# A change to a kernel

A Trainium2 kernel in raw Bass. Each change is traced through the code before it is run; then its result is given, and at the end why.

## The inputs

The reference program's inputs, by name, type and shape:

~~~text
x: float32 [16, 256, 128]
ctx_768: float32 [16, 64, 96]
L0_attn_Wq: float32 [128, 128]
L0_attn_bq: float32 [128]
L0_attn_Wk: float32 [128, 128]
L0_attn_bk: float32 [128]
L0_attn_Wv: float32 [128, 128]
L0_attn_bv: float32 [128]
L0_attn_Wo: float32 [128, 128]
L0_attn_bo: float32 [128]
L0_xattn_Wq: float32 [128, 128]
L0_xattn_bq: float32 [128]
L0_xattn_Wk: float32 [96, 128]
L0_xattn_bk: float32 [128]
L0_xattn_Wv: float32 [96, 128]
L0_xattn_bv: float32 [128]
L0_xattn_W1: float32 [128, 256]
L0_xattn_b1: float32 [256]
L0_xattn_W2: float32 [256, 128]
L0_xattn_b2: float32 [128]
L0_ffn_router_w: float32 [16, 128]
L0_ffn_gate_up_w: float32 [16, 128, 256]
L0_ffn_down_w: float32 [16, 128, 128]
L0_ffn_shared_gate_w: float32 [256, 128]
L0_ffn_shared_up_w: float32 [256, 128]
L0_ffn_shared_down_w: float32 [128, 256]
~~~

## The kernel

This version passes the check below. Parts that the changes do not touch are left out, as marked.

~~~python
import numpy as np
import concourse.bass as bass
from concourse import mybir
from contextlib import ExitStack
F32 = mybir.dt.float32
BF16 = mybir.dt.bfloat16
I32 = mybir.dt.int32
U32 = mybir.dt.uint32
ACT = mybir.ActivationFunctionType
ALU = mybir.AluOpType
AX = mybir.AxisListType
B, S, E = 16, 256, 128
# ... lines 13 to 18 left out
NE, TOPK, ED, SD = 16, 2, 128, 256
CAP = B * S + 128
TILES = B * S * TOPK // 128 + NE
ROWS = B * S * TOPK
SLOT = E + 16
RING = 8
# ... lines 25 to 59 left out
def at_least(eng, sem, value):
    if not isinstance(value, int) or value > 0:
        eng.wait_ge(sem, value)
def decoder(nc, t, out, phases="ABC"):
    ctx = ExitStack()
    with ctx:
# ... lines 66 to 78 left out
        e_ = Sems("expert_")
        h_ = Sems("shared_")
        g_ = Sems("gather_")
        X = sb("x_rows", [128, NT, E])
        constants = sb("constants", list(t["constants"].shape))
        held, at = {}, 0
# ... lines 85 to 87 left out
        ident, same_head, outside, head_of_row = (held[n] for n in ("ident", "same_head", "outside", "head_of_row"))
# ... lines 89 to 105 left out
        x3T = sb("x3T", [128, B * S])
        wgu = sb("wgu", [E, NE, 2 * ED])
        ck32 = x3T[:, 0:2 * B * M].rearrange("p (b a k) -> p b a k", a=2, k=M)
        ckres = x3T[:, 2 * B * M:4 * B * M].rearrange("p (b a k) -> p b a k", a=2, k=M)
        ckpart = wgu[:, 0:12, :].rearrange("p e h -> p (e h)").bitcast(BF16).rearrange("p (i b a k) -> p i b a k", i=3, a=2, k=M)
# ... lines 111 to 147 left out
        shT = sb("shT", [128, 6, 128])
        wd = kbd[0][:, :, :, :, :].rearrange("p j n a k -> p (j n a k)").bitcast(F32).rearrange("p (e c) -> p e c", c=E)
# ... lines 150 to 170 left out
        tile_of = sb("tile_of", [128, 4])
        tails = sb("tails", [1, NE], I32)
        tile_row = sb("tile_row", [1, 2, 128], I32)
        gate = sb("gate", [128, NT * TOPK])
        xt = [sb(f"xt{i}", [128, SLOT]) for i in range(RING)]
        xtT = [sb(f"xtT{i}", [E, 128]) for i in range(2)]
        sg = [sb(f"sg{i}", [128, ED]) for i in range(2)]
        eh = [sb(f"eh{i}", [128, ED]) for i in range(2)]
        ehT = [sb(f"ehT{i}", [ED, 128]) for i in range(2)]
        ey = [sb(f"ey{i}", [128, E]) for i in range(4)]
        sgs = probs[:, 0:4, :].rearrange("p (c i) n -> p c (i n)", c=2)
        shs = probs[:, 4:8, :].rearrange("p (c i) n -> p c (i n)", c=2)
        ring_space = [qs[0][:, :, :].rearrange("p j q -> p (j q)"), qs[1][:, :, :].rearrange("p j q -> p (j q)"),
                      kbd[1][:, :, :, :, :].rearrange("p j n a k -> p (j n a k)")]
        yrow = [ring_space[min(i // 2, 2)][:, 1024 * (i - 2 * min(i // 2, 2)):1024 * (i - 2 * min(i // 2, 2)) + 1024].bitcast(F32)
                .rearrange("p (k c) -> p k c", c=E) for i in range(RING)]
        CV_BANKS = (2, 3, 6, 7)
# ... lines 188 to 193 stand in the diff
        def loop2(eng, body, n):
            for k in (0, 1):
                body(k, 0, k)
            with eng.Fori(1, n // 2 - 1) as i:
                for k in (0, 1):
# ... lines 199 to 205 stand in the diff
                    if not isinstance(k, int) or 0 <= k - lag < n:
# ... lines 207 to 225 stand in the diff
            with eng.Fori(alone // 2, B // 2 - 1) as i:
                body(2 * i, 0, True, True)
                body(2 * i + 1, 1, True, True)
            body(B - 2, 0, True, False)
            body(B - 1, 1, False, False)
        def numbers(eng, where, most):
            return nc.values_load_multi_w_load_instructions(where, engines=[eng.engine], min_val=0, max_val=most,
                                                            skip_runtime_bounds_check_because="the plan keeps them in range")[1]
        CROSS = "B" in phases
        def routed(b):
            return "C" in phases and (not isinstance(b, int) or 0 <= b < B)
        def wait_apart(eng, *waits):
            held = [(sem, v if isinstance(v, int) else eng.to_reg(v)) for sem, v in waits]
            eng.wait_ge(w_("began"), 1)
            for sem, v in held:
                at_least(eng, sem, v)
# ... lines 242 to 244 left out
        def _(sp):
            def load(dst, src, sem="weights", **how):
                sp.dma_start(dst, src, **how).then_inc(w_(sem), 16)
# ... lines 248 to 276 left out
            def regroup(s, b, p, keys):
                at = 0 if keys else S * p
                at_least(sp, s("pair"), 4 * (b - 1))
                for k in range(3):
                    sp.wait_ge(s("part"), 3 * b + k + 1)
                    for i in range(NP):
                        if Q_PART[i] == k:
                            sp.dma_start(qs[p][16 * i:16 * i + 16, :, :], part[:, k, at:at + S]).then_inc(s("got"), 16)
                        if keys and K_PART[i] == k:
                            sp.dma_start(kbd[p][16 * i:16 * i + 16].rearrange("r j n a k -> r j (n a k)"),
                                         part[:, k, S:3 * S]).then_inc(s("got"), 16)
                    if k == 0 and not keys:
                        sp.dma_start(ckbd[p][0:KROWS, :, :, :].rearrange("r j a k -> r j (a k)"),
                                     ck_scr[:, :, :, bass.ds(2 * M * b, 2 * M)].rearrange("i r j n -> (i r) j n")).then_inc(s("got"), 16)
                        at_least(sp, s("od"), b - 1)
                        sp.dma_start(cvbd[p][:, :, :], cvbd_all[:, bass.ds(b, 1), :, :].squeeze(1)).then_inc(s("got"), 16)
                wait_apart(sp, (s("got"), GOT[keys] * b + GOT[keys]))
            regroup(s_, 0, 0, True)
            sp.wait_ge(w_("ckpart"), 3)
            for i, k in enumerate(K_PART):
                sp.dma_start(ck_scr[i].rearrange("r j n -> (r j) n"), ckpart[:, k].rearrange("p b a k -> p (b a k)")).then_inc(w_("ck_put"), 16)
            sp.wait_ge(w_("ck_put"), 16 * NP)
            load(wgu[:, :, :], t["L0_ffn_gate_up_w"].rearrange("e c h -> c e h"), "experts")
            loop(sp, lambda b, p, one, two: one and regroup(s_, b + 1, 1 - p, True))
            if "B" in phases:
                sp.wait_ge(w_("cv"), 8)
                regroup(c_, 0, 0, False)
                sp.wait_ge(w_("set"), 5)
                for e in range(NE):
                    sp.dma_start(xs[NE * CAP + 128 * e:NE * CAP + 128 * (e + 1), :], zero_rows[:, NE + e:NE + e + SLOT]).then_inc(e_("zeros"), 16)
                sp.wait_ge(s_("pair"), 4 * B)
                load(wd, t["L0_ffn_down_w"].rearrange("e c h -> c e h"), "experts")
                loop(sp, lambda b, p, one, two: one and regroup(c_, b + 1, 1 - p, False))
            ov = out.rearrange("b (u p) c -> p (b u) c", p=128)
            if "C" not in phases:
                sp.wait_ge((c_ if "B" in phases else s_)("x_new"), B)
                sp.dma_start(ov, X[:, :, :]).then_inc(w_("stored"), 16)
                sp.wait_ge(w_("stored"), 16)
                return
            sp.wait_ge(r_("tails"), 1)
            with sp.Fori(0, NE // 4) as i:
                for q, end in enumerate(numbers(sp, tails[0:1, bass.ds(4 * i, 4)], NE * CAP - 128)):
                    sp.dma_start(xs[bass.ds(end, 128), :], zero_rows[:, bass.ds(4 * i + q, SLOT)]).then_inc(e_("zeros"), 16)
            sp.wait_ge(e_("zeros"), 16 * 2 * NE)
            sp.wait_ge(r_("sent"), 64 * B)
# ... lines 322 to 336 stand in the diff
                             ys[512 * b:512 * (b + 1), :].rearrange("(u p k) c -> p u (k c)", p=128, k=TOPK)).then_inc(got, 16)
            for q in range(4):
                sp.wait_ge(e_(f"out{q}"), 16 * (TILES // 4))
            for b in range(RING):
                rows_back(b)
            for b in range(B):
                sp.wait_ge(g_("x_out"), b + 1)
                if b + RING < B:
                    rows_back(b + RING)
                sp.dma_start(ov[:, 2 * b:2 * b + 2, :], X[:, 2 * b:2 * b + 2, :]).then_inc(w_("stored"), 16)
            sp.wait_ge(w_("stored"), 16 * B)
        @block.gpsimd
        def _(pool):
            g = nc.gpsimd
            def rstd_of(s, b, mv=mv, veps=veps, rstd=rstd):
                wait_apart(pool, (s("aggr"), 2 * b + 2), (s("norm"), 2 * b))
                g.tensor_scalar(veps[:, :], mv[:, :, 1], EPS, None, ALU.add).then_inc(s("veps"), 1)
# ... lines 354 to 364 left out
            g.tensor_copy(identb[:, :], ident).then_inc(w_("ordered"), 1)
            g.memset(cvbd_all[:, :, :, :], 0.0).then_inc(w_("zeroed"), 1)
            g.memset(ck32, 0.0).then_inc(w_("zeroed"), 1)
            def add_bias(s, b, bias):
                pool.wait_ge(s("norm"), 2 * b + 2)
                g.tensor_tensor(X[:, bass.ds(2 * b, 2), :], X[:, bass.ds(2 * b, 2), :],
                                bias.unsqueeze(1).to_broadcast([128, 2, E]), ALU.add).then_inc(s("x_biased"), 1)
            def self_start(b, p):
                wait_apart(pool, (s_("xnT"), b + 1), (s_("vtok_ps"), b))
                for first, step, n, to in RUNS:
                    last = g.tensor_copy(xg[:, :, to:to + n],
                                         xnT[:, first:first + step * (n - 1) + 1:step].unsqueeze(1).to_broadcast([128, H, n]))
                last.then_inc(s_("xg"), 1)
                pool.wait_ge(s_("qk32"), 4 * b + 4)
                for dst, of in ((kg, k32), (qg, qkz)):
                    for first, step, n, to in RUNS:
                        src = of[p][:, first:first + step * (n - 1) + 1:step]
                        last = g.tensor_tensor(dst[p][:, :, to:to + n], src.unsqueeze(1).to_broadcast([128, H, n]),
                                               head_of_row[:, :].unsqueeze(2).to_broadcast([128, H, n]), ALU.mult)
                    last.then_inc(s_("kgqg"), 1)
            def self_body(b, p, one, two):
# ... lines 386 to 394 left out
                g.tensor_tensor(v, v, outside[:, :].unsqueeze(2).to_broadcast([128, NB, BLOCK]), ALU.mult).then_inc(s_("gmasked"), 1)
                wait_apart(pool, (s_("gq_rcp"), b + 1))
                g.tensor_scalar(pgq[:, :], pgq[:, :], gstat[:, 3:4], None, ALU.mult).then_inc(s_("gq_norm"), 1)
# ... lines 398 to 418 left out
            if "B" in phases:
                def route_slots(b, p):
                    pool.wait_ge(r_("counts"), b + 1)
                    g.tensor_tensor(rowpos[:, :, :], counts[:, 0:2, :],
                                    used[p][:, :].unsqueeze(1).to_broadcast([128, 2, NE]), ALU.add).then_inc(r_("rowpos"), 1)
                    g.tensor_tensor(used[1 - p][:, :], counts[:, 2, :], used[p][:, :], ALU.add).then_inc(r_("rowpos"), 1)
                    wait_apart(pool, (r_("rowpos"), 2 * b + 2), (r_("onehot"), 2 * b + 2))
                    for u in range(2):
                        g.tensor_tensor(picked[:, u, :, :], onehot[:, bass.ds(2 * b + u, 1), :, :].squeeze(1),
                                        rowpos[:, u, :].unsqueeze(1).to_broadcast([128, TOPK, NE]), ALU.mult).then_inc(r_("picked"), 1)
                    pool.wait_ge(r_("picked"), 2 * b + 2)
                    cells = picked[:, :, :, :].rearrange("p u k e -> p (u k) e")
                    for i, n in enumerate((8, 4, 2, 1)):
                        to = cells[:, :, 0:n] if n > 1 else slots[:, :].unsqueeze(2)
                        g.tensor_tensor(to, cells[:, :, 0:n], cells[:, :, n:2 * n], ALU.add).then_inc(r_("slotf"), 1)
# ... lines 434 to 437 left out
                    g.tensor_copy(xn3[p][:, :, :, E:E + 1].rearrange("p u k o -> p (u k) o").bitcast(I32),
                                  row_of[:, bass.ds(4 * b, 4)].unsqueeze(2)).then_inc(r_("named"), 1)
# ... lines 440 to 460 left out
            if "C" in phases:
                def rows_out(k, i, p):
                    wait_apart(pool, (e_("y"), k + 1))
                    pool.indirect_dma_start(ys, bass.IndirectOffsetOnAxis(xt[p][:, E:E + 1].bitcast(I32), 0),
                                            ey[p % 4][:, :], None).then_inc(e_(f"out{p % 4}"), 16)
                skewed(pool, [(rows_out, 0)], TILES)
        @block.vector
        def _(dve):
            v = nc.vector
            def context_biases():
                dve.wait_ge(w_("setup_ps"), 2)
                v.tensor_tensor(bo_[:, :], MISC[:, 0:E], rows[:, 0, :], ALU.add).then_inc(w_("bo_"), 1)
                v.tensor_tensor(cb1_[:, :], MISC[:, E:E + 2], cols[:, 6:8], ALU.add).then_inc(w_("bo_"), 1)
# ... lines 474 to 482 left out
            def stats(s, b, arrived, st=st, mv=mv):
                arrived(b)
                for u in range(2):
                    v.bn_stats(st[:, u, :], X[:, bass.ds(2 * b + u, 1), :].squeeze(1)).then_inc(s("stats"), 1)
# ... lines 487 to 489 left out
            def normalise(s, b):
                dve.wait_ge(s("rstd"), b + 1)
                at_least(dve, s("xT_ps"), b)
                for u in range(2):
                    v.tensor_scalar(xn[:, u, :], X[:, bass.ds(2 * b + u, 1), :].squeeze(1), mv[:, u, 0:1], rstd[:, u:u + 1],
                                    ALU.subtract, ALU.mult).then_inc(s("norm"), 1)
            def split_rest(s, b, p, n, at=0):
                r = res[:, 0:n]
                dve.wait_ge(s("part"), 3 * b + 1)
                v.tensor_tensor(r, qkz[p][:, 0:n], part[:, 0, at:at + n], ALU.subtract).then_inc(s("res"), 1)
                dve.wait_ge(s("res"), b + 1)
                v.tensor_copy(part[:, 1, at:at + n], r).then_inc(s("part"), 1)
                dve.wait_ge(s("part"), 3 * b + 2)
                v.tensor_tensor(part[:, 2, at:at + n], r, part[:, 1, at:at + n], ALU.subtract).then_inc(s("part"), 1)
            def row_max(s, b, u, half):
                use = 4 * b + 2 * u + half
                dve.wait_ge(s("scores"), use + 1)
                bank = P1[half]
# ... lines 508 to 520 left out
            def attended(s, b):
# ... lines 522 to 524 left out
                v.tensor_tensor(attT[:, :], OD[:, 0:S], rden[:, :], ALU.mult).then_inc(s("attT"), 1)
# ... lines 526 to 530 left out
            def self_vg(b, p):
                dve.wait_ge(s_("vtok_ps"), b + 1)
                v.tensor_tensor(vg[p][:, :], A1[:, 2 * E:3 * E], same_head[:, :], ALU.mult).then_inc(s_("vg"), 1)
            def self_end(b):
# ... lines 535 to 537 left out
                v.tensor_tensor(xb, OD[:, 0:2 * E].rearrange("p (u c) -> p u c", u=2), xb, ALU.add).then_inc(s_("x_new"), 1)
            def cross_arrived(b):
                dve.wait_ge(s_("x_new"), b + 1)
            def self_body(b, p, one, two):
# ... lines 542 to 554 left out
                v.tensor_reduce(gstat[:, 0:1], MISC[:, 0:S], AX.X, ALU.max, negate=True).then_inc(s_("gq_bias"), 1)
                dve.wait_ge(s_("gq_bias"), 2 * b + 1)
                v.tensor_scalar(gstat[:, 1:2], gstat[:, 0:1], SCALE, None, ALU.mult).then_inc(s_("gq_bias"), 1)
# ... lines 558 to 574 left out
                elif CROSS:
                    dve.wait_ge(s_("xT_ps"), B)
# ... lines 577 to 579 left out
                v.tensor_tensor(gtmp[:, :, :], MISC[:, 0:128].rearrange("p (h g) -> p h g", g=NGLOB),
                                same_head[:, ::D].unsqueeze(2).to_broadcast([128, H, NGLOB]), ALU.mult).then_inc(s_("gtmp"), 1)
# ... lines 582 to 609 left out
            if "B" in phases:
                def cross_end(b):
                    dve.wait_ge(c_("y_ps"), b + 1)
                    dve.wait_ge(c_("x_biased"), b + 1)
                    xb = X[:, bass.ds(2 * b, 2), :]
                    v.tensor_tensor(xb, OD[:, 0:2 * E].rearrange("p (u c) -> p u c", u=2), xb, ALU.add).then_inc(c_("x_new"), 1)
                number = experts[:, 0:NE]
                def route_normalise(b, p):
                    dve.wait_ge(r_("rstd"), b + 1)
                    at_least(dve, r_("sent"), 64 * (b - 1))
                    if isinstance(b, int) and b == 0:
                        dve.wait_ge(w_("set"), 7)
                    for u in range(2):
                        v.tensor_scalar(xn3[p][:, u, 0, 0:E], X[:, bass.ds(2 * b + u, 1), :].squeeze(1), mv3[:, u, 0:1],
                                        rstd3[:, u:u + 1], ALU.subtract, ALU.mult).then_inc(r_("norm"), 1)
                def route_pick(b):
# ... lines 626 to 631 left out
                    v.tensor_copy(topv[:, bass.ds(2 * b, 2), :], top8[:, :, 0:TOPK])
# ... lines 633 to 635 left out
                    for u in range(2):
                        v.tensor_tensor(onehot[:, bass.ds(2 * b + u, 1), :, :].squeeze(1), number.unsqueeze(1).to_broadcast([128, TOPK, NE]),
                                        topf[:, u, :].unsqueeze(2).to_broadcast([128, TOPK, NE]), ALU.is_equal).then_inc(r_("onehot"), 1)
                    dve.wait_ge(r_("onehot"), 2 * b + 2)
                    oh = onehot[:, bass.ds(2 * b, 2), :, :]
                    v.tensor_tensor(both[:, :, :], oh[:, :, 0, :], oh[:, :, 1, :], ALU.add).then_inc(r_("both"), 1)
# ... lines 642 to 648 left out
                def cross_body(b, p, one, two):
# ... lines 650 to 658 left out
                    if not isinstance(b, int) or b > 0:
                        cross_end(b - 1)
                    if one:
                        split_rest(c_, b + 1, 1 - p, S, (1 - p) * S)
                    route(b, p, 0)
                    if two:
                        normalise(c_, b + 2)
                    route(b, p, 1)
                    attended(c_, b)
                loop(dve, cross_body, 4)
                cross_end(B - 1)
                for b in (B, B + 1):
# ... lines 671 to 684 stand in the diff
                    step[0] += 1
                    ins.then_inc(r_("plan"), 1)
                    dve.wait_ge(r_("plan"), step[0])
                end = used[0]
                dve.wait_ge(r_("slot"), B)
                v.tensor_copy(tails[0:1, :], end[0:1, :]).then_inc(r_("tails"), 1)
                then(v.tensor_tensor(plan[:, COUNT, :], end[:, :], experts[:, NE:2 * NE], ALU.subtract))
                then(v.tensor_scalar(plani[:, 0, :], plan[:, COUNT, :], 127.0, None, ALU.add))
                then(v.tensor_scalar(plani[:, 1, :], plani[:, 0, :], 7, None, ALU.arith_shift_right))
                then(v.tensor_copy(plan[:, TL, :], plani[:, 1, :]))
                then(v.memset(plan[:, ONE, :], 1.0))
                then(v.tensor_tensor_scan(plan[:, CUM, :], plan[:, ONE, :], plan[:, TL, :], 0.0, ALU.mult, ALU.add))
                then(v.tensor_scalar(plan[:, MET, :], plan[:, CUM, :], experts[:, 2 * NE:2 * NE + 1], None, ALU.is_le))
                then(v.tensor_tensor(plan[:, AHEAD, :], plan[:, MET, :], plan[:, TL, :], ALU.mult))
                then(v.tensor_reduce(tile_of[:, 0:1], plan[:, MET, :], AX.X, ALU.add))
                then(v.tensor_reduce(tile_of[:, 1:2], plan[:, AHEAD, :], AX.X, ALU.add))
                then(v.tensor_tensor(tile_of[:, 2:3], experts[:, 2 * NE:2 * NE + 1], tile_of[:, 1:2], ALU.subtract))
                then(v.tensor_scalar(tile_of[:, 2:3], tile_of[:, 2:3], 128.0, None, ALU.mult))
# ... lines 703 to 712 stand in the diff
                def tile(k, i, p):
# ... lines 714 to 725 stand in the diff
                    for u in range(2):
                        xu = X[:, 2 * b + u:2 * b + u + 1, :].squeeze(1)
                        for k in range(TOPK):
                            if k:
                                dve.wait_ge(g_("first"), 2 * b + u + 1)
                            last = v.scalar_tensor_tensor(xu, yrow[b % RING][:, 2 * u + k, :], gate[:, 4 * b + 2 * u + k:4 * b + 2 * u + k + 1], xu,
                                                          ALU.mult, ALU.add)
# ... lines 733 to 746 stand in the diff
            a_ = nc.scalar
            def context():
                act.wait_ge(w_("setup_ps"), 1)
                for i in range(2):
                    a_.copy(ctxT[:, 512 * i:512 * i + 512], PS[2 + i][0:EC, :]).then_inc(w_("ctxT"), 1)
                act.wait_ge(w_("zeroed"), 2)
                for i in range(2):
                    act.wait_ge(w_("setup_ps"), 2 + i + 1)
                    for a in range(2):
                        h = slice(64 * a, 64 * a + 64)
                        a_.activation(ck32[h, 8 * i:8 * i + 8, a, :], PS[4 + i][h, :].rearrange("p (b k) -> p b k", k=M), ACT.Identity,
                                      bias=cols[h, 4:5]).then_inc(w_("ck32"), 1)
                for i in range(4):
                    act.wait_ge(w_("setup_ps"), 4 + i + 1)
                    value_cells(a_, cvbd_all[:, 4 * i:4 * i + 4, :, :], PS[CV_BANKS[i]], w_("cv"))
                act.wait_ge(w_("setup_ps"), 9)
                a_.copy(rwT[:, :], PS[4][:, 0:NE]).then_inc(w_("turned"), 1)
                for i in range(2):
                    a_.copy(shT[:, 3 * i:3 * i + 3, :], PS[5 + i][:, 0:384].rearrange("p (i c) -> p i c", i=3)).then_inc(w_("turned"), 1)
            def self_start(b, p):
                act.wait_ge(s_("xT_ps"), b + 1)
                at_least(act, s_("vtok_ps"), b)
                a_.copy(xnT[:, :], A0[:, 0:S]).then_inc(s_("xnT"), 1)
            def first_part(s, b, p, n, made, got, at=0):
                act.wait_ge(s("qk32"), made)
                at_least(act, s("got"), got)
                a_.copy(part[:, 0, at:at + n], qkz[p][:, 0:n]).then_inc(s("part"), 1)
            def self_start2(b, p):
                act.wait_ge(s_("qk_ps"), 2 * b + 2)
                a_.activation(qkz[p][:, 0:S], A0[:, 0:S], ACT.Identity, bias=cols[:, 0:1]).then_inc(s_("qk32"), 1)
                kz = qkz[p][:, S:3 * S].rearrange("p (n a k) -> p n a k", a=2, k=BLOCK)
                for a in range(2):
                    h = slice(64 * a, 64 * a + 64)
                    a_.activation(kz[h, :, a, :], A0[h, S:2 * S].rearrange("p (n k) -> p n k", k=BLOCK), ACT.Identity,
                                  bias=cols[h, 1:2]).then_inc(s_("qk32"), 1)
                first_part(s_, b, p, 3 * S, 4 * b + 3, GOT[True] * b)
                a_.activation(k32[p][:, :], A0[:, S:2 * S], ACT.Identity, bias=cols[:, 1:2]).then_inc(s_("qk32"), 1)
            def self_start_values(b, p):
                act.wait_ge(s_("vdup_ps"), b + 1)
                value_cells(a_, vbd[p][:, :, :, :], A1, s_("vbd"))
            def self_start3(b, p):
                act.wait_ge(s_("vtok_ps"), b + 1)
                act.wait_ge(s_("vg"), b + 1)
                a_.copy(vtok[p][:, :, :], A1[:, 0:2 * E].rearrange("p (u c) -> p u c", u=2)).then_inc(s_("vtok"), 1)
            def exps(s, b, which):
                for i in which:
# ... lines 793 to 795 left out
                    a_.activation(probs[:, 2 * i:2 * i + 2, :], P2[i % 2][:, :].rearrange("p (j q) -> p j q", j=2),
                                  ACT.Exp, scale=SCALE).then_inc(s("probs"), 1)
            def cross_start(b, p):
                act.wait_ge(c_("xT_ps"), b + 1)
                a_.copy(xnT[:, :], A0[:, 0:S]).then_inc(c_("xnT"), 1)
            def cross_start2(b, p):
                act.wait_ge(c_("q_ps"), b + 1)
                a_.activation(qkz[p][:, 0:S], A0[:, 0:S], ACT.Identity, bias=cols[:, 3:4]).then_inc(c_("qk32"), 1)
                if isinstance(b, int) and b == 0:
                    act.wait_ge(s_("got"), GOT[True] * B)
                first_part(c_, b, p, S, b + 1, GOT[False] * (b - 1), p * S)
            def cross_hidden(b):
                act.wait_ge(c_("h_ps"), b + 1)
                for i in range(2):
                    a_.activation(hT[:, i, :], MISC[:, i * S:(i + 1) * S], ACT.Relu, bias=cb1_[:, i:i + 1]).then_inc(c_("h"), 1)
            def self_body(b, p, one, two):
# ... lines 812 to 821 left out
                a_.activation(pgq[:, :], MISC[:, 0:S], ACT.Exp, bias=gstat[:, 1:2], scale=SCALE,
# ... lines 823 to 828 left out
                a_.activation(probs_g[:, :], P2[0][:, 0:S], ACT.Exp, scale=SCALE).then_inc(s_("gexp"), 1)
# ... lines 830 to 832 left out
                a_.copy(pgqT[:, :, :], MISC[:, 0:256].rearrange("p (u c) -> p u c", u=2)).then_inc(s_("pgqT"), 1)
# ... lines 834 to 840 left out
            if "B" in phases:
                def route_turn(b):
                    act.wait_ge(r_("xT_ps"), b + 1)
                    at_least(act, r_("logit_ps"), b)
                    a_.copy(x3s[:, :], A1[:, 0:S]).then_inc(r_("xnT"), 1)
                    a_.copy(x3T[:, bass.ds(S * b, S)], A1[:, 0:S]).then_inc(r_("xnT"), 1)
                def route_twin(b, p):
                    act.wait_ge(r_("norm"), 2 * b + 2)
                    a_.copy(xn3[p][:, :, 1, 0:E], xn3[p][:, :, 0, 0:E]).then_inc(r_("twin"), 1)
                def route_logits(b):
                    act.wait_ge(r_("logit_ps"), b + 1)
                    at_least(act, r_("topi"), 2 * b)
                    a_.copy(logits[:, :, :], MISC[:, 0:2 * NE].rearrange("p (u e) -> p u e", e=NE)).then_inc(r_("logits"), 1)
                def route_counts(b):
                    act.wait_ge(r_("count_ps"), b + 1)
                    at_least(act, r_("rowpos"), 2 * b)
                    a_.copy(counts[:, :, :], MISC[:, 0:3 * NE].rearrange("p (i e) -> p i e", e=NE)).then_inc(r_("counts"), 1)
                def cross_body(b, p, one, two):
# ... lines 859 to 862 left out
                    if not isinstance(b, int) or b > 0:
# ... lines 864 to 873 left out
                loop(act, cross_body, 4)
                cross_hidden(B - 1)
                for b in (B - 2, B - 1):
                    if routed(b):
                        route_turn(b)
                        route_twin(b, b % 2)
                        route_logits(b)
                        route_counts(b)
# ... lines 882 to 911 stand in the diff
            pe.wait_ge(w_("weights"), 16 * W_LOADS)
            def context():
                pe.wait_ge(w_("later"), 16 * W_LATER)
                for i in range(B * M // 128):
                    last = tr(PS[2 + i // 4][0:EC, (i % 4) * 128:(i % 4) * 128 + 128], ctx_rows[:, i, :], ident[:, :])
                last.then_inc(w_("setup_ps"), 1)
                mm(MISC[:, 0:E], cols[:, 2:3].to_broadcast([128, 128]), wo[:, :], start=True, stop=True)
                for i in range(2):
                    last = mm(MISC[:, E + i:E + i + 1], cw1[:, i * 128:(i + 1) * 128], cols[:, 5:6], start=True, stop=True)
# ... lines 921 to 923 left out
                for i in range(2):
                    mm(PS[4 + i][:, :], cwk[:, :], ctxT[:, 512 * i:512 * i + 512], start=True, stop=True).then_inc(w_("setup_ps"), 1)
                for i in range(4):
                    if CV_BANKS[i] == 7:
                        pe.wait_ge(w_("bo_"), 2)
                    for j in range(4):
                        bb = 4 * i + j
                        for a in range(2):
                            last = mm(PS[CV_BANKS[i]][64 * a:64 * a + 64, j * 128:(j + 1) * 128], ctxT[:, bb * M:(bb + 1) * M], cwv[:, :],
# ... lines 933 to 936 left out
                tr(PS[4][:, 0:NE], rw_rows[:, :], ident[0:NE, 0:NE])
                for i in range(6):
                    last = tr(PS[5 + i // 3][:, (i % 3) * 128:(i % 3) * 128 + 128], sh_rows[:, i, :], ident[:, :])
# ... lines 940 to 944 left out
            def columns(s, b, free):
                pe.wait_ge(s("norm"), 2 * b + 2)
                at_least(pe, s("qk32"), free * b)
                for u in range(2):
                    last = tr(A0[:, u * 128:(u + 1) * 128], xn[:, u, :], ident[:, :])
                last.then_inc(s("xT_ps"), 1)
            def self_project(b, p):
                pe.wait_ge(s_("xnT"), b + 1)
                for i, w in enumerate((wq, wk)):
                    mm(A0[:, i * S:(i + 1) * S], w[:, :], xnT[:, :], start=True, stop=True).then_inc(s_("qk_ps"), 1)
            def self_values(b):
                at_least(pe, s_("vtok"), b)
                at_least(pe, s_("vg"), b)
                for n in range(NB):
                    for a in range(2):
                        last = mm(A1[64 * a:64 * a + 64, n * E:(n + 1) * E], xnT[:, n * BLOCK:(n + 1) * BLOCK], wv[:, :], start=True, stop=True)
                last.then_inc(s_("vdup_ps"), 1)
            def self_project2(b, p):
                pe.wait_ge(s_("vbd"), 2 * b + 2)
                pe.wait_ge(s_("xg"), b + 1)
                for u in range(2):
                    mm(A1[:, u * E:(u + 1) * E], xnT[:, u * 128:(u + 1) * 128], wv[:, :], start=True, stop=True)
                mm(A1[:, 2 * E:3 * E], xg[:, :, :].rearrange("p h g -> p (h g)"), wv[:, :],
                   start=True, stop=True).then_inc(s_("vtok_ps"), 1)
            def turn_shift(s, b):
                pe.wait_ge(s("mpart"), 2 * b + 2)
                for u in range(2):
                    last = tr(P1[1][:, :].bitcast(BF16)[SHIFT:128, u * 128:(u + 1) * 128],
                              mparts[:, u, :, :].rearrange("p i h -> p (i h)"), identb[:, :])
                last.then_inc(s("mT_ps"), 1)
            def weigh(s, b, p, i, values, blocks):
                pe.wait_ge(s("probs"), 4 * b + i + 1)
                w = S // blocks
                for n in range(blocks):
                    for jj, j in enumerate(STEP_PAIRS[i]):
                        rows = 32 * (j // 2)
                        mm(OD[rows:rows + 32, n * w:(n + 1) * w], values(n, j), probs[:, 2 * i + jj, n * w:(n + 1) * w],
                           start=(j % 2 == 0 and n == 0), stop=False, skip_group_check=True)
                for jj, j in enumerate(STEP_PAIRS[i]):
                    rows = 32 * (j // 2)
                    last = mm(OD[rows:rows + 32, S:2 * S], key_ones[:, j % 2, :], probs[:, 2 * i + jj, :],
# ... lines 986 to 992 left out
            def cross_project(b, p):
                pe.wait_ge(c_("xnT"), b + 1)
                mm(A0[:, 0:S], cwq[:, :], xnT[:, :], start=True, stop=True).then_inc(c_("q_ps"), 1)
            def self_body(b, p, one, two):
# ... lines 997 to 1002 left out
                for u in range(2):
                    for half in range(2):
                        if u == 0:
                            at_least(pe, s_("mT") if half else s_("nmax"), (3 * b if half else 4 * b))
                        else:
                            pe.wait_ge(s_("nmax"), 4 * b + half + 1)
# ... lines 1009 to 1026 left out
                mm(MISC[:, 0:S], qg[p][:, :, :].rearrange("p h g -> p (h g)"), k32[p][:, :], start=True, stop=True).then_inc(s_("gq_ps"), 1)
# ... lines 1028 to 1053 left out
                mm(P2[0][:, 0:S], shift_glob[SHIFT:128, :], qs[p][SHIFT:128, 0, :], start=False, stop=True).then_inc(s_("gk_ps"), 1)
# ... lines 1055 to 1060 left out
                mm(OD[:, S:2 * S], same_head[:, :], probs_g[:, :], start=False, stop=True, skip_group_check=True).then_inc(s_("od"), 1)
# ... lines 1062 to 1077 left out
            if "B" in phases:
# ... lines 1079 to 1083 left out
                def cross_out(b):
# ... lines 1085 to 1088 left out
                    last.then_inc(c_("y_ps"), 1)
                def route_turn(b, p):
                    pe.wait_ge(r_("norm"), 2 * b + 2)
                    at_least(pe, r_("xnT"), 2 * b)
                    for u in range(2):
                        last = tr(A1[:, u * 128:(u + 1) * 128], xn3[p][:, u, 0, 0:E], ident[:, :])
                    last.then_inc(r_("xT_ps"), 1)
                def route_logits(b):
                    pe.wait_ge(r_("xnT"), 2 * b + 2)
                    for u in range(2):
                        last = mm(MISC[:, u * NE:(u + 1) * NE], x3s[:, u * 128:(u + 1) * 128], rwT[:, :], start=True, stop=True)
                    last.then_inc(r_("logit_ps"), 1)
                def route_count(b):
                    pe.wait_ge(r_("both"), b + 1)
                    mm(MISC[:, 0:NE], aheadb[:, 0:128], both[:, 0, :], start=True, stop=True)
                    mm(MISC[:, NE:2 * NE], aheadb[:, 0:128], both[:, 1, :], start=True, stop=False)
                    mm(MISC[:, NE:2 * NE], aheadb[:, 128:256], both[:, 0, :], start=False, stop=True)
                    mm(MISC[:, 2 * NE:3 * NE], aheadb[:, 128:256], both[:, 0, :], start=True, stop=False)
                    mm(MISC[:, 2 * NE:3 * NE], aheadb[:, 128:256], both[:, 1, :], start=False, stop=True).then_inc(r_("count_ps"), 1)
                def cross_body(b, p, one, two):
# ... lines 1109 to 1111 left out
                    for u in range(2):
                        for half in range(2):
                            if u == 0:
                                at_least(pe, c_("mT") if half else c_("nmax"), (3 * b if half else 4 * b))
                            else:
                                pe.wait_ge(c_("nmax"), 4 * b + half + 1)
                            for j in range(4):
                                last = mm(P1[half][:, j * 128:(j + 1) * 128], qs[p][0:KROWS, 4 * half + j, u * 128:(u + 1) * 128],
                                          ckbd[p][0:KROWS, 4 * half + j, :, :].rearrange("r a k -> r (a k)"), start=True, stop=True)
# ... lines 1121 to 1123 left out
                        if u == 0 and (not isinstance(b, int) or b > 0):
# ... lines 1125 to 1127 left out
                    if not isinstance(b, int) or b > 0:
# ... lines 1129 to 1132 left out
                    def pair(i):
                        pe.wait_ge(c_("mT"), 3 * b + (2 if i < 2 else 3))
                        for jj, j in enumerate(STEP_PAIRS[i]):
                            last = mm(P2[i % 2][:, jj * S:(jj + 1) * S], ckbd[p][:, j, :, :].rearrange("p a k -> p (a k)"), qs[p][:, j, :],
# ... lines 1137 to 1158 left out
                if routed(B - 3):
                    pe.wait_ge(r_("counts"), B - 2)
                cross_hidden(B - 1)
                cross_out(B - 1)
                for b in (B - 2, B - 1):
                    if routed(b):
                        if b == B - 1:
                            route_turn(b, 1)
                        at_least(pe, r_("counts"), b)
# ... lines 1168 to 1232 stand in the diff
        src = bank[64 * a:64 * a + 64, :].rearrange("p (ng jj a d) -> p ng jj a d", jj=2, a=2, d=D)[:, :, :, a, :]
        full = dst[64 * a:64 * a + 64].rearrange("p n (g jj) c -> p (n g) (jj c)", jj=2)
        for jj in range(2):
            cell = jj * 48 + a * D
            last = eng.copy(full[:, :, cell:cell + D], src[:, :, jj, :])
        last.then_inc(sem, 1)
_INS = ["x", "ctx_768", "L0_attn_Wq", "L0_attn_bq", "L0_attn_Wk", "L0_attn_bk", "L0_attn_Wv", "L0_attn_bv",
        "L0_attn_Wo", "L0_attn_bo", "L0_xattn_Wq", "L0_xattn_bq", "L0_xattn_Wk", "L0_xattn_bk", "L0_xattn_Wv",
        "L0_xattn_bv", "L0_xattn_W1", "L0_xattn_b1", "L0_xattn_W2", "L0_xattn_b2", "L0_ffn_router_w",
# ... lines 1242 to 1256 left out
~~~

## The check

Each version is built for the chip and then run in the instruction-level simulator with its race detector on. The run must end, and the outputs must be finite and agree with the reference within bounds. A version can fail by a data race, a semaphore race, a deadlock, NaN or inf, wrong values, a read of memory that it has not written, or a refusal by the build. The simulator fills memory that was never written with NaN and refuses most reads of bytes that still belong to an earlier tile.

## Change 1, to the kernel above

~~~diff
--- before.py
+++ after.py
@@ -188,6 +188,8 @@
         PS = [ctx.enter_context(nc.psum_tensor(f"ps{i}", [128, 512], F32)) for i in range(8)]
         A0, A1, MISC = PS[0], PS[1], PS[7]
         P1, P2, OD = PS[2:4], PS[4:6], PS[6]
+        XT, GU, HT, YT = PS[0], PS[1:3], PS[3], PS[4]
+        SHARED_IN, SHARED_OUT = PS[5:7], PS[7]
         ck_scr = nc.dram_tensor("ck_scr", (NP, 2 * D, PAIRS, 2 * B * M), BF16, kind="Internal").ap()
         xs = nc.dram_tensor("expert_in", (NE * CAP + NE * 128, SLOT), F32, kind="Internal").ap()
         ys = nc.dram_tensor("expert_out", (ROWS + 2 * NE * 128, E), F32, kind="Internal").ap()
@@ -199,7 +201,9 @@
                     body(2 * i + k, i, k)
             for k in (0, 1):
                 body(n - 2 + k, n // 2 - 1, k)
-        def skewed(eng, stages, n, before=None):
+        EARLY = 2
+        MIXED = B // 2 - EARLY
+        def skewed(eng, stages, n, mixed=None):
             most = max(lag for _, lag in stages)
             def at(k, i, q):
                 for f, lag in stages:
@@ -207,19 +211,16 @@
                         f(k - lag, i - (lag + RING - 1 - q) // RING, (q - lag) % RING)
             for k in range(RING):
                 at(k, 0, k)
-            with eng.Fori(1, n // RING) as i:
-                if before:
-                    before(i)
+            with eng.Fori(1, MIXED + 1) as i:
+                for q in range(RING):
+                    if mixed:
+                        mixed(i + EARLY - 1, q)
+                    at(RING * i + q, i, q)
+            with eng.Fori(MIXED + 1, n // RING) as i:
                 for q in range(RING):
                     at(RING * i + q, i, q)
             for k in range(n, n + most):
                 at(k, k // RING, k % RING)
-        EARLY = 2
-        def later_units(shared, after=None):
-            for u in range(EARLY, B // 2):
-                shared(u, u // 2, u % 2)
-                if after:
-                    after(u)
         def loop(eng, body, alone=2):
             for b in range(alone):
                 body(b, b % 2, True, True)
@@ -322,15 +323,9 @@
             sp.wait_ge(e_("tile_row"), 1)
             def tile_in(k, i, p):
                 wait_apart(sp, (e_("xT_ps"), k - 3), (e_(f"out{p % 4}"), 16 * (2 * i + p // 4 - 1) if not isinstance(i, int) or i > 0 else 0))
-                if isinstance(k, int):
-                    first = sp.value_load(tile_row[0:1, 0, bass.ds(k, 1)], min_val=0, max_val=NE * CAP + 128 * (NE - 1))
-                else:
-                    first = loaded_first[p]
+                first = sp.value_load(tile_row[0:1, 0, bass.ds(k, 1)], min_val=0, max_val=NE * CAP + 128 * (NE - 1))
                 sp.dma_start(xt[p][:, :], xs[bass.ds(first, 128), :]).then_inc(e_(f"in{p % 4}"), 16)
-            loaded_first = []
-            def load_first(i):
-                loaded_first[:] = numbers(sp, tile_row[0:1, 0, bass.ds(RING * i, RING)], NE * CAP + 128 * (NE - 1))
-            skewed(sp, [(tile_in, 0)], TILES, load_first)
+            skewed(sp, [(tile_in, 0)], TILES)
             def rows_back(b):
                 got, base = (g_(f"got{b % 4}"), 0) if b % RING < 4 else (e_(f"in{b % 4}"), 16 * (TILES // 4))
                 sp.dma_start(yrow[b % RING][:, :, :].rearrange("p (u k) c -> p u (k c)", k=TOPK),
@@ -671,14 +666,23 @@
                     for stage in range(2):
                         route(b, b % 2, stage)
             if "C" in phases:
-                def shared(u, i, p):
-                    for c in range(2):
-                        dve.wait_ge(h_("silu"), 2 * u + c + 1)
-                        at_least(dve, h_("y_ps"), u)
-                        v.tensor_tensor(shs[:, c, :], PS[2 * c + 1][:, :], sgs[:, c, :], ALU.mult).then_inc(h_("h"), 1)
+                def shared_gated(u, c, bank):
+                    dve.wait_ge(h_("silu"), 2 * u + c + 1)
+                    at_least(dve, h_("y_ps"), u)
+                    v.tensor_tensor(shs[:, c, :], bank[:, :], sgs[:, c, :], ALU.mult).then_inc(h_("h"), 1)
+                def shared_end(u, bank):
                     dve.wait_ge(h_("y_ps"), u + 1)
                     xu = X[:, bass.ds(4 * u, 4), :]
-                    v.tensor_tensor(xu, PS[4 + p][:, :].rearrange("p (t c) -> p t c", t=4), xu, ALU.add).then_inc(h_("x"), 1)
+                    v.tensor_tensor(xu, bank[:, :].rearrange("p (t c) -> p t c", t=4), xu, ALU.add).then_inc(h_("x"), 1)
+                def shared(u):
+                    for c in range(2):
+                        shared_gated(u, c, (SHARED_IN[1], GU[1])[c])
+                    shared_end(u, (SHARED_OUT, HT)[u])
+                def mixed(u, q):
+                    if q in (1, 4):
+                        shared_gated(u, q // 4, SHARED_IN[1])
+                    if q == 7:
+                        shared_end(u, SHARED_OUT)
                 COUNT, TL, CUM, MET, AHEAD, ONE = range(6)
                 step = [0]
                 def then(ins):
@@ -703,10 +707,10 @@
                 then(v.scalar_tensor_tensor(tile_of[:, 2:3], tile_of[:, 0:1], float(CAP), tile_of[:, 2:3], ALU.mult, ALU.add))
                 then(v.tensor_scalar(tile_of[:, 2:3], tile_of[:, 2:3], float(NE * CAP + 128 * (NE - 1)), None, ALU.min))
                 v.tensor_scalar(tile_of[:, 3:4], tile_of[:, 0:1], float(NE - 1), None, ALU.min).then_inc(e_("tile_of"), 1)
-                shared(0, 0, 0)
+                shared(0)
                 dve.wait_ge(e_("map_ps"), 1)
-                v.tensor_copy(tile_row[0:1, :, :], MISC[0:1, 0:256].rearrange("p (i k) -> p i k", i=2)).then_inc(e_("tile_row"), 1)
-                shared(1, 0, 1)
+                v.tensor_copy(tile_row[0:1, :, :], XT[0:1, 0:256].rearrange("p (i k) -> p i k", i=2)).then_inc(e_("tile_row"), 1)
+                shared(1)
                 dve.wait_ge(g_("gate_exp"), 1)
                 then(v.tensor_scalar(gate[:, :], gate[:, :], 1.0, None, ALU.add))
                 then(v.reciprocal(gate[:, :], gate[:, :]))
@@ -714,12 +718,12 @@
                     dve.wait_ge(e_("silu"), k + 1)
                     at_least(dve, e_("hT_ps"), k - 1)
                     p = p % 2
-                    v.tensor_tensor(eh[p][:, :], PS[2 + p][:, ED:2 * ED], sg[p][:, :], ALU.mult).then_inc(e_("h"), 1)
+                    v.tensor_tensor(eh[p][:, :], GU[p][:, ED:2 * ED], sg[p][:, :], ALU.mult).then_inc(e_("h"), 1)
                 def tile_end(k, i, p):
                     dve.wait_ge(e_("y_ps"), k + 1)
                     at_least(dve, e_(f"out{p % 4}"), 16 * (2 * i + p // 4))
-                    v.tensor_copy(ey[p % 4][:, :], PS[6 + p % 2][:, 0:E]).then_inc(e_("y"), 1)
-                skewed(dve, [(tile, 0), (tile_end, 2)], TILES)
+                    v.tensor_copy(ey[p % 4][:, :], YT[:, 0:E]).then_inc(e_("y"), 1)
+                skewed(dve, [(tile, 0), (tile_end, 2)], TILES, mixed)
                 def combine(b):
                     got, base = (g_(f"got{b % 4}"), 0) if b % RING < 4 else (e_(f"in{b % 4}"), 16 * (TILES // 4))
                     dve.wait_ge(got, base + 16 * (b // RING + 1))
@@ -733,14 +737,8 @@
                             if k == 0:
                                 last.then_inc(g_("first"), 1)
                     last.then_inc(g_("x_out"), 1)
-                def two_combined(u):
-                    if u > EARLY:
-                        for b in (2 * (u - EARLY - 1), 2 * (u - EARLY - 1) + 1):
-                            combine(b)
-                dve.wait_ge(h_("x"), EARLY)
-                later_units(shared, two_combined)
                 dve.wait_ge(h_("x"), B // 2)
-                for b in range(B - 2 * EARLY - 2, B):
+                for b in range(B):
                     combine(b)
         @block.scalar
         def _(act):
@@ -882,30 +880,32 @@
             if "C" in phases:
                 act.wait_ge(r_("both"), B)
                 a_.activation(gate[:, :], topv[:, :, :].rearrange("p t k -> p (t k)"), ACT.Exp, scale=-1.0).then_inc(g_("gate_exp"), 1)
-                def shared(u, i, p):
+                def shared_silu(u, c, bank):
+                    act.wait_ge(h_("gu_ps"), 2 * u + c + 1)
+                    at_least(act, h_("h"), 2 * (u - 1) + c + 1)
+                    a_.activation(sgs[:, c, :], bank[:, :], ACT.Silu).then_inc(h_("silu"), 1)
+                for u in range(EARLY):
                     for c in range(2):
-                        act.wait_ge(h_("gu_ps"), 2 * u + c + 1)
-                        at_least(act, h_("h"), 2 * u)
-                        a_.activation(sgs[:, c, :], PS[2 * c][:, :], ACT.Silu).then_inc(h_("silu"), 1)
-                shared(0, 0, 0)
-                shared(1, 0, 1)
+                        shared_silu(u, c, (SHARED_IN[0], GU[0])[c])
+                def mixed(u, q):
+                    if q in (1, 4):
+                        shared_silu(u, q // 4, SHARED_IN[0])
                 def turn(k, i, p):
                     act.wait_ge(e_("xT_ps"), k + 1)
                     at_least(act, e_("gu_ps"), k - 1)
                     p = p % 2
-                    a_.copy(xtT[p][:, :], PS[p][:, 0:128]).then_inc(e_("xtT"), 1)
+                    a_.copy(xtT[p][:, :], XT[:, 0:128]).then_inc(e_("xtT"), 1)
                 def silu(k, i, p):
                     act.wait_ge(e_("gu_ps"), k + 1)
                     at_least(act, e_("h"), k - 1)
                     p = p % 2
-                    a_.activation(sg[p][:, :], PS[2 + p][:, 0:ED], ACT.Silu).then_inc(e_("silu"), 1)
+                    a_.activation(sg[p][:, :], GU[p][:, 0:ED], ACT.Silu).then_inc(e_("silu"), 1)
                 def turn_h(k, i, p):
                     act.wait_ge(e_("hT_ps"), k + 1)
                     at_least(act, e_("y_ps"), k - 1)
                     p = p % 2
-                    a_.copy(ehT[p][:, :], PS[4 + p][:, 0:128]).then_inc(e_("ehT"), 1)
-                skewed(act, [(turn, 0), (silu, 1), (turn_h, 2)], TILES)
-                later_units(shared)
+                    a_.copy(ehT[p][:, :], HT[:, 0:128]).then_inc(e_("ehT"), 1)
+                skewed(act, [(turn, 0), (silu, 1), (turn_h, 2)], TILES, mixed)
         @block.tensor
         def _(pe):
             mm, tr = nc.tensor.matmul, nc.tensor.transpose
@@ -1168,65 +1168,66 @@
                         route_logits(b)
                         route_count(b)
             if "C" in phases:
-                def shared_in(u, i, p, c):
-                    at_least(pe, h_("h"), 2 * (u - 1) + c + 1 if not isinstance(u, int) or u > 0 else 0)
+                def shared_in(u, c, banks):
+                    at_least(pe, h_("h"), 2 * u + c - (0 if banks is SHARED_IN else 1))
                     for k in range(2):
-                        last = mm(PS[2 * c + k][:, :], shT[:, 2 * k + c, :], x3T[:, bass.ds(512 * u, 512)], start=True, stop=True)
+                        last = mm(banks[k][:, :], shT[:, 2 * k + c, :], x3T[:, bass.ds(512 * u, 512)], start=True, stop=True)
                     last.then_inc(h_("gu_ps"), 1)
-                def shared_out(u, i, p):
-                    pe.wait_ge(h_("h"), 2 * u + 2)
-                    at_least(pe, h_("x"), u - 1)
-                    for j in range(4):
+                def shared_out(u, half, bank):
+                    if half == 0:
+                        pe.wait_ge(h_("h"), 2 * u + 2)
+                        at_least(pe, h_("x"), u)
+                    for j in (2 * half, 2 * half + 1):
                         for c in range(2):
-                            last = mm(PS[4 + p][:, j * E:(j + 1) * E], shs[:, c, j * 128:(j + 1) * 128], shT[:, 4 + c, :], start=(c == 0), stop=(c == 1))
-                    last.then_inc(h_("y_ps"), 1)
-                def shared(u, i, p):
-                    shared_in(u, i, p, 0)
-                    shared_in(u, i, p, 1)
-                    shared_out(u, i, p)
+                            last = mm(bank[:, j * E:(j + 1) * E], shs[:, c, j * 128:(j + 1) * 128], shT[:, 4 + c, :], start=(c == 0), stop=(c == 1))
+                    if half == 1:
+                        last.then_inc(h_("y_ps"), 1)
+                def shared(u):
+                    shared_in(u, 0, SHARED_IN)
+                    shared_in(u, 1, GU)
+                    for half in range(2):
+                        shared_out(u, half, (SHARED_OUT, HT)[u])
+                def mixed(u, q):
+                    if q in (0, 3):
+                        shared_in(u, q // 3, SHARED_IN)
+                    if q in (6, 7):
+                        shared_out(u, q - 6, SHARED_OUT)
                 pe.wait_ge(r_("xnT"), 2 * B)
                 pe.wait_ge(c_("x_new"), B)
                 pe.wait_ge(r_("counts"), B)
-                shared(0, 0, 0)
+                shared(0)
                 pe.wait_ge(e_("tile_of"), 1)
                 for i in range(2):
-                    last = tr(MISC[0:1, i * 128:(i + 1) * 128], tile_of[:, 2 + i:3 + i], ident[:, :])
+                    last = tr(XT[0:1, i * 128:(i + 1) * 128], tile_of[:, 2 + i:3 + i], ident[:, :])
                 last.then_inc(e_("map_ps"), 1)
-                shared(1, 0, 1)
+                shared(1)
                 pe.wait_ge(h_("x"), EARLY)
                 pe.wait_ge(e_("tile_row"), 1)
                 pe.wait_ge(w_("experts"), 32)
-                loaded = []
-                def load_experts(i):
-                    loaded[:] = numbers(pe, tile_row[0:1, 1, bass.ds(RING * i - 3, RING + 2)], NE - 1)
-                def expert_of(k, place):
-                    if isinstance(k, int):
-                        return pe.value_load(tile_row[0:1, 1, bass.ds(k, 1)], min_val=0, max_val=NE - 1)
-                    return loaded[place]
+                def expert_of(k):
+                    return pe.value_load(tile_row[0:1, 1, bass.ds(k, 1)], min_val=0, max_val=NE - 1)
                 def turn(k, i, p):
                     pe.wait_ge(e_(f"in{p % 4}"), 16 * (2 * i + p // 4 + 1))
-                    at_least(pe, e_("xtT"), k - 1)
-                    tr(PS[p % 2][:, 0:128], xt[p][:, 0:E], ident[:, :]).then_inc(e_("xT_ps"), 1)
+                    at_least(pe, e_("xtT"), k)
+                    tr(XT[:, 0:128], xt[p][:, 0:E], ident[:, :]).then_inc(e_("xT_ps"), 1)
                 def gate_up(k, i, p):
-                    which = expert_of(k, (p + 1) % RING + 2)
+                    which = expert_of(k)
                     p = p % 2
                     pe.wait_ge(e_("xtT"), k + 1)
                     at_least(pe, e_("h"), k - 1)
-                    mm(PS[2 + p][:, 0:2 * ED], xtT[p][:, :], wgu[:, bass.ds(which, 1), :].squeeze(1), start=True, stop=True).then_inc(e_("gu_ps"), 1)
+                    mm(GU[p][:, 0:2 * ED], xtT[p][:, :], wgu[:, bass.ds(which, 1), :].squeeze(1), start=True, stop=True).then_inc(e_("gu_ps"), 1)
                 def turn_h(k, i, p):
                     p = p % 2
                     pe.wait_ge(e_("h"), k + 1)
-                    at_least(pe, e_("ehT"), k - 1)
-                    tr(PS[4 + p][:, 0:128], eh[p][:, :], ident[:, :]).then_inc(e_("hT_ps"), 1)
+                    at_least(pe, e_("ehT"), k)
+                    tr(HT[:, 0:128], eh[p][:, :], ident[:, :]).then_inc(e_("hT_ps"), 1)
                 def down(k, i, p):
-                    which = expert_of(k, (p + 3) % RING)
+                    which = expert_of(k)
                     p = p % 2
                     pe.wait_ge(e_("ehT"), k + 1)
-                    at_least(pe, e_("y"), k - 1)
-                    mm(PS[6 + p][:, 0:E], ehT[p][:, :], wd[:, bass.ds(which, 1), :].squeeze(1), start=True, stop=True).then_inc(e_("y_ps"), 1)
-                skewed(pe, [(turn, 0), (gate_up, 1), (turn_h, 2), (down, 3)], TILES, load_experts)
-                pe.wait_ge(e_("y"), TILES)
-                later_units(shared)
+                    at_least(pe, e_("y"), k)
+                    mm(YT[:, 0:E], ehT[p][:, :], wd[:, bass.ds(which, 1), :].squeeze(1), start=True, stop=True).then_inc(e_("y_ps"), 1)
+                skewed(pe, [(turn, 0), (gate_up, 1), (turn_h, 2), (down, 3)], TILES, mixed)
 W_LOADS, W_LATER = 6, 19
 def value_cells(eng, dst, bank, sem):
     for a in range(2):
~~~

### Trace

**Step 1. The hunks.**
- PSUM names: XT=PS0, GU=PS1,PS2, HT=PS3, YT=PS4, SHARED_IN=PS5,PS6, SHARED_OUT=PS7.
- `skewed`: `before` becomes `mixed(u, q)`, called before each slot. The loop splits at MIXED; `later_units` goes.
- SP: one `value_load` of `tile_row` per tile replaces the batch.
- DVE: shared work splits into `shared_gated` and `shared_end`; `tile_row` is copied from XT; tiles use GU and YT; `combine` runs wholly at the end.
- ACT: `shared_silu`, with `sgs` guarded per c; turns read XT and HT.
- PE: `shared_in` takes banks, `shared_out` comes in halves, single-bank waits become `k`, and `expert_of` loads each value. `wait_ge(e_("y"), TILES)` goes.

**Step 2. Trip counts.** TILES = 16·256·2/128 + 16 = 80, so n//RING = 10. B//2 = 8 and MIXED = 6. The first Fori runs i=1..6 with u = i+1 = 2..7; the second runs i=7..9. Static slots 0..7, 8..55 mixed, 56..79, then the tail 80..82 cover every tile once. Units 0 and 1 are static, so all 8 units occur. At u=7, `bass.ds(512*u,512)` ends at 4096 = B·S, and X rows end at 32.

**Step 3. Banks against the previous phase.** Are PS5, PS6 and PS7 free at `shared(0)`? PE waits `r_("xnT")` 2B, `c_("x_new")` B and `r_("counts")` B. PS6 is OD, whose last reader is `cross_end(B-1)`, which increments `x_new`. PS7 is MISC, last read by ACT's `counts` copy. PS5 is P2[1], read by `exps`; `weigh` waits for `probs` before the OD product that leads to `y_ps` and `x_new`. PS1 closes by `xnT`. The map transpose moves to PS0, which the earlier version already wrote at this point under these waits.

**Step 4. Static units.** In unit 0, `shared_in(0,0,SHARED_IN)` waits h≥0 and `shared_in(0,1,GU)` waits h≥−1, so neither waits. ACT reads PS5 then PS1; DVE reads PS6 then PS2, which match the c order. `shared_out` waits h≥2 and writes PS7; `shared_end(0)` reads PS7. In unit 1 both ins wait h≥2, so all four banks have been consumed. ACT's silu precedes each h by `silu`. The output goes to HT after h≥4 and x≥1. `shs` is rewritten only after `at_least(dve, h_("y_ps"), u)`, here 1. `sgs` c=0 for u=1 waits h≥1 and c=1 waits h≥2, the increments of the readers of each half.

PE then waits `h_("x")` 2 and `e_("tile_row")` 1. That closes HT, GU and XT before the tiles use them.

**Step 5. Single-buffered tile banks.**
- XT: `turn(k)` waits `xtT`≥k, so tile k−1 was copied out.
- HT: `ehT`≥k, likewise.
- YT: `down(k)` waits `y`≥k, which is `tile_end(k-1)`.
- GU stays double: `gate_up(k)` waits h≥k−1, and tile k−2's DVE read follows its silu.
- The SBUF pairs keep their waits: xtT by `gu_ps` k−1, sg by `h` k−1, eh by `hT_ps` k−1, ehT by `y_ps` k−1.

The Trainium skill's PSUM page makes any two engines in one bank and quadrant a collision even at different columns. Here ACT and DVE both read GU[p], but DVE waits `e_("silu")`. Every write-read pair is ordered.

**Step 6. Do the tighter waits form a cycle?** At PE slot k:
- `turn(k)` needs ACT slot k−1's first instruction, hence PE turn(k−1).
- `gate_up(k-1)` needs `xtT`≥k and `h`≥k−2, which is DVE tile(k−3).
- `turn_h(k-2)` needs DVE tile(k−2), fed by ACT silu(k−2) in ACT slot k−1, fed by gate_up(k−2) in PE slot k−1. It also needs `ehT`≥k−2, ACT turn_h(k−3) in slot k−1, fed by PE slot k−1.
- `down(k-3)` needs y≥k−3, which is tile_end(k−4) in DVE slot k−2, fed by down(k−4) in PE slot k−1.

All lead to earlier PE slots. Output DMA waits reach back four tiles and do not close a loop.

**Step 7. Mixed work, trip i=1, u=2.** Slots are 8..15.
- PE q=0: h≥4, already true from unit 1; it writes PS5,PS6; gu_ps becomes 5.
- ACT q=1: gu_ps≥5, h≥3; silu becomes 5.
- DVE q=1: silu≥5, y_ps≥2; h becomes 5. Before it DVE finishes slot 8: tile(8) needs PE slot 9, tile_end(6) needs down(6) in PE slot 9.
- PE q=3 (slot 11): waits h≥5. PE has already issued slots 8–10, so the producer is reachable.
- ACT q=4: gu_ps≥6, h≥4. DVE q=4: h becomes 6, after DVE slot 11, which needs PE and ACT slot 12; ACT's own q=4 work needs only PE q=3.
- PE q=6 (slot 14): h≥6 and x≥2. PE slots 12 and 13 are past.
- PE q=7: the second half; y_ps becomes 3. DVE q=7: waits 3, x becomes 3.

Slots 12 and 13 on PE need DVE tiles 10 and 11, in DVE slots 10 and 11, before DVE's q=4 wait. No cycle appears.

**Step 8. Middle and last mixed trips.** At u=5, q=0 waits h≥10, which is unit 4's second gated read of PS6; q=6 waits x≥5, unit 4's read of PS7. At u=7 (slots 48..55), y_ps reaches 8 and x reaches 8. `dve.wait_ge(h_("x"), B // 2)` is then satisfiable.

**Step 9. The split `shared_out`.** Between halves PE writes PS0–PS4 only. Each j group is opened with `start=(c == 0)` and closed before the next, so clearing bits over PS7 harms no open sum. `shs` stays untouched between halves because unit u+1 waits y_ps≥u+1.

**Step 10. Loads and removed waits.** SP and PE both wait `tile_row` before any `value_load`. With k = 8i+q, and k−1 or k−3 on PE, indices stay in 0..79 of 128. Bounds match the static calls. Is there a register shortage? Each PE body now has 16 such loads instead of one batch of ten; the allocator's limit is not printed, so this stays a small doubt. The dropped `e_("y")` TILES wait stood before the later units; no PE work now follows the tail.

**Step 11. The end.** `combine(b)` keeps its `got` and `first` waits, and x≥8 covers the X updates. SP's `rows_back(b+8)` still follows `x_out`. `rows_back` starts after all `out` counts reach 320, independent of DVE's moved combines. The order of X additions changes little.

**Step 12. Weighing.** No fault was found. The riskiest access is the one-bank YT reuse under interleaved shared work, closed by `at_least(pe, e_("y"), k)`, and next PS6's rewrite at q=3, closed by h≥2u+1. The forecast is a pass, with residual doubt over registers at the build.

Verdict before the run: it passes the check (chance of passing: 86 in 100).

### Result

The version passed the check. It also gave the right result on a Trainium2 chip.

## Why change 1 passed

A near version deadlocked:

~~~text
DeadlockException: Deadlock detected!
simulate(): machine quiescent with 13 timeline(s) still parked — deadlock:
  Core 0: PE waits for DVE, DVE waits for ACT, ACT waits for PE.
  The program has branches, so an instruction said to be still to come may never run.
  Core 0: PE is stuck at I-7007 (Matmult, kernel.py:1174): shared_h (Sem219) is 4 and must be >= 5. DVE I-3468 (TensorTensor, kernel.py:672) would add 1, but comes 6 instructions after I-3455, where DVE is stuck; 1 more instruction would add to it.
[cut]
~~~

From that version to this one:

~~~diff
--- before.py
+++ after.py
@@ -680,6 +680,6 @@
                     shared_end(u, (SHARED_OUT, HT)[u])
                 def mixed(u, q):
-                    if q in (2, 4):
-                        shared_gated(u, q // 2 - 1, SHARED_IN[1])
+                    if q in (1, 4):
+                        shared_gated(u, q // 4, SHARED_IN[1])
                     if q == 7:
                         shared_end(u, SHARED_OUT)
@@ -889,6 +889,6 @@
                         shared_silu(u, c, (SHARED_IN[0], GU[0])[c])
                 def mixed(u, q):
-                    if q in (1, 3):
-                        shared_silu(u, q // 2, SHARED_IN[0])
+                    if q in (1, 4):
+                        shared_silu(u, q // 4, SHARED_IN[0])
                 def turn(k, i, p):
                     act.wait_ge(e_("xT_ps"), k + 1)
@@ -1189,8 +1189,8 @@
                         shared_out(u, half, (SHARED_OUT, HT)[u])
                 def mixed(u, q):
-                    if q in (0, 2):
-                        shared_in(u, q // 2, SHARED_IN)
-                    if q in (5, 6):
-                        shared_out(u, q - 5, SHARED_OUT)
+                    if q in (0, 3):
+                        shared_in(u, q // 3, SHARED_IN)
+                    if q in (6, 7):
+                        shared_out(u, q - 6, SHARED_OUT)
                 pe.wait_ge(r_("xnT"), 2 * B)
                 pe.wait_ge(c_("x_new"), B)
~~~

The place most likely to break is PE's second `shared_in` of a mixed unit. With one SHARED_IN pair it must wait `2 * u + c`, so for u=2, c=1 it needs h≥5, which only DVE's `shared_gated(2, 0)` supplies.

Here DVE does that at q=1, ahead of its slot 9. It has passed slot 8, whose `tile(8)` and `tile_end(6)` need PE work no later than PE slot 9. PE waits at q=3 (`if q in (0, 3):`), with slots 8 to 10 already issued, so the producer can always run. The second pair holds too: DVE q=4 needs PE slot 12, and `shared_out` at q=6 follows PE slot 13.

The near version put DVE's first gate at q=2 and PE's second input also at q=2. DVE then had to finish slot 9 first. Its `tile(9)` needs `silu(9)` in ACT slot 10, where `turn(10)` comes first and needs PE's `turn(10)`. That stands behind the blocked PE instruction. The message agrees: PE at I-7007 has shared_h 4 and needs 5, in the ring PE, DVE, ACT. The part printed does not name the waits of DVE and ACT; those two are likely.

The rule comes from code and message: an instruction behind a blocked wait in its engine's stream cannot satisfy that wait. The Trainium skill agrees that matmuls start in program order and that ScalarE and VectorE queues are strict FIFO.

The trace in hindsight. The forecast was right. Step 7 decided it: it set PE's q=3 wait (slots 8 to 10 issued) against DVE's q=1 gate, which needs PE slot 9.

Step 4 is false at "`shared_in(0,1,GU)` waits h≥−1": 2·0 + 1 − 1 is 0; still no wait. Step 6 is false at "Output DMA waits reach back four tiles" for SP: `tile_in` waits for `16 * (2 * i + p // 4 - 1)`, which is tile k−8; four holds for `tile_end`. Neither changes the finding.

Step 3's handover of PS5 leaned on left-out lines around `exps` and `weigh`. Step 12 ranked YT reuse above the placement that the near version shows to be tighter. The pass settles step 10's register doubt: the build accepted 16 loads per PE body.

To carry over. When side work is interleaved into a skewed pipeline over a single bank pair, take each cross-engine wait and find the last slot its producer's engine must finish first. The waiting engine must already have issued every slot that chain needs.
